# A change to a kernel

A Trainium2 kernel in Tile. Each change is traced through the code before it is run; then its result is given, and at the end why.

## The inputs

From the reference program:

~~~python
kernel_name = 'mk_flamingo_gated_d1_seqx_r4_439fe1'
~~~

The reference program's inputs, by name, type and shape:

~~~text
x: float32 [8, 256, 512]
ctx_2048: float32 [8, 256, 512]
g_xattn: float32 [1]
g_ffn: float32 [1]
L0_xattn_Wq: float32 [1024, 512]
L0_xattn_Wk: float32 [512, 128]
L0_xattn_Wv: float32 [512, 128]
L0_xattn_Wsk: float32 [512, 128]
L0_xattn_Wsv: float32 [512, 128]
L0_xattn_Wo: float32 [512, 512]
L0_ffn_w_router: float32 [512, 128]
L0_ffn_w_gate: float32 [512, 2048]
L0_ffn_w_up: float32 [512, 2048]
L0_ffn_w_down: float32 [256, 512]
L0_ffn_amplitudes: float32 [128, 8, 2]
L0_ffn_expert_scale: float32 [128]
L0_ffn_shared_w_gate: float32 [512, 512]
L0_ffn_shared_w_up: float32 [512, 512]
L0_ffn_shared_w_down: float32 [512, 512]
~~~

## The kernel

This version passes the check below. Parts that the changes do not touch are left out, as marked.

~~~python
from contextlib import ExitStack
from itertools import chain
import concourse.bass as bass
import concourse.tile as tile
from concourse import mybir
from concourse._compat import with_exitstack
from concourse.masks import make_identity
F32 = mybir.dt.float32
I32 = mybir.dt.int32
AF = mybir.ActivationFunctionType
ALU = mybir.AluOpType
AX = mybir.AxisListType
P = 128
B, T, HID = 8, 256, 512
NT = T // P
NC = HID // P
H, HK, D = 32, 8, 16
G = H // HK
NPAIR = HK // 2
Q = 32
NB = T // Q
NW = 3
WIN = 64
COLS = 2 * NW * Q
NK, I = 8, 256
E, TOPK = 128, 4
SI = 512
NSI = SI // P
LN_EPS, EPS = 1e-5, 1e-8
MASKED = 1e32
# ... lines 31 to 54 left out
):
    nc = tc.nc
    const = ctx.enter_context(tc.tile_pool(name="const", bufs=1))
    one = ctx.enter_context(tc.tile_pool(name="one", bufs=1))
    two = ctx.enter_context(tc.tile_pool(name="two", bufs=2))
    three = ctx.enter_context(tc.tile_pool(name="three", bufs=3))
    four = ctx.enter_context(tc.tile_pool(name="four", bufs=4))
    small = ctx.enter_context(tc.tile_pool(name="small", bufs=4))
    PS = bass.MemoryType.PSUM
    ps_sc = ctx.enter_context(tc.tile_pool(name="ps_sc", bufs=4, space=PS))
    ps_one = ctx.enter_context(tc.tile_pool(name="ps_one", bufs=1, space=PS))
    ps_gu = ctx.enter_context(tc.tile_pool(name="ps_gu", bufs=1, space=PS))
    sums = ctx.enter_context(
        tc.tile_pool(name="sums", bufs=1, space=bass.MemoryType.DRAM)
    )
    turns = [0]
    def next_bank(name):
        turns[0] += 1
        return ps_gu.tile([P, 2, T], F32, tag=f"gu{turns[0] % 3}", name=name)
    queue = []
    given = [-1.0]
    now = [0.0]
    GAP = 0.007
    def hold():
        me = object()
        queue.append(me)
        while queue[0] is not me or now[0] < given[0] + GAP:
            yield 0.4
    def give():
        queue.pop(0)
        given[0] = now[0]
    loaded = {}
    def load(b):
        xt = three.tile([P, NT, HID], F32, tag="x", name=f"x_{b}")
        nc.sync.dma_start(xt, x[b].rearrange("(t p) d -> p t d", p=P))
        return xt
    def load_context(b):
        ctT = one.tile([P, NC, T], F32, tag="sT" if b == 1 else "ctT", name=f"ctT_{b}")
        nc.sync.dma_start(ctT, context_t[b].rearrange("(c p) t -> p c t", p=P))
        return ctT
    def weight(src, rows, cols, name, eng):
        t = const.tile([P, rows // P, cols], F32, tag=name, name=name)
        eng.dma_start(t, src.rearrange("(c p) n -> p c n", p=P))
        return t
    loaded[0] = load(0), load_context(0)
    wsk_sb = weight(wsk, HID, HK * D, "wsk", nc.scalar)
    wk_sb = weight(wk, HID, HK * D, "wk", nc.scalar)
    wq_sb = const.tile([P, 2 * NC, HID], F32, tag="wq", name="wq")
    for half, eng in enumerate((nc.scalar, nc.sync)):
        eng.dma_start(
            wq_sb[:, half * NC : (half + 1) * NC, :],
            wq[half * HID : (half + 1) * HID].rearrange("(c p) n -> p c n", p=P),
        )
    wsv_sb = weight(wsv, HID, HK * D, "wsv", nc.scalar)
    wv_sb = weight(wv, HID, HK * D, "wv", nc.sync)
    loaded[1] = load(1), load_context(1)
    ident = const.tile([P, P], F32, tag="ident", name="ident")
    make_identity(nc, ident)
    neghalf = const.tile([P, NT], F32, tag="neghalf", name="neghalf")
    nc.gpsimd.memset(neghalf, -0.5)
    def norm(xt, tiles, name):
        n = len(tiles)
        stats = small.tile([P, NT, 6], F32, tag="stats", name=f"st_{name}")
        mv = small.tile([P, NT, 2], F32, tag="mv", name=f"mv_{name}")
        for j, t in enumerate(tiles):
            nc.vector.bn_stats(stats[:, j, :], xt[:, t, :])
            nc.vector.bn_aggr(mv[:, j, :], stats[:, j, :])
        veps = small.tile([P, NT], F32, tag="veps", name=f"ve_{name}")
        nc.vector.tensor_scalar(veps[:, :n], mv[:, :n, 1], LN_EPS, None, op0=ALU.add)
        rstd = small.tile([P, NT], F32, tag="rstd", name=f"rs_{name}")
        nc.gpsimd.tensor_tensor(rstd[:, :n], veps[:, :n], neghalf[:, :n], ALU.pow)
        def normed():
            xns = []
            for j, t in enumerate(tiles):
                xn = two.tile([P, HID], F32, tag="xn", name=f"xn_{name}_{t}")
                nc.vector.tensor_scalar(
                    xn, xt[:, t, :], mv[:, j, 0:1], rstd[:, j : j + 1],
                    op0=ALU.subtract, op1=ALU.mult,
                )
                xns.append(xn)
            return xns
        return normed
    def transposed(dst, src, t, name, bank):
        pt = bank([P, NC, P], f"tr_{name}_{t}")
        for c in range(NC):
            nc.tensor.transpose(pt[:, c, :], src[:, c * P : (c + 1) * P], ident)
        return lambda: nc.scalar.copy(dst[:, :, t * P : (t + 1) * P], pt)
    first_normed = norm(loaded[0][0], range(NT), "a0")()
    rows_i = const.tile([P, 1], I32, tag="rows_i", name="rows_i")
    nc.gpsimd.iota(rows_i, pattern=[[0, 1]], base=0, channel_multiplier=1)
    odd_i = const.tile([P, 1], I32, tag="odd_i", name="odd_i")
    nc.vector.tensor_scalar(
        odd_i, rows_i, D, D.bit_length() - 1, op0=ALU.bitwise_and, op1=ALU.logical_shift_right
    )
    kmask = const.tile([P, 2], F32, tag="kmask", name="kmask")
# ... lines 150 to 153 left out
    dist = three.tile([P, NPAIR, COLS], F32, tag="pr", name="dist")[:, 0, : NW * Q]
    slope = const.tile([P, 1], F32, tag="slope", name="slope")
# ... lines 156 to 170 left out
    nbias = const.tile([P, HK, NW * Q], F32, tag="nbias", name="nbias")
# ... lines 172 to 175 left out
    vpad = const.tile([P, NT * 2, (2 * HK + 1) * D], F32, tag="vpad", name="vpad")
    nc.gpsimd.memset(vpad.rearrange("p a n -> p (a n)"), 0.0)
    vbd = const.tile([P, P // Q, NT * 2, HK, 2 * D], F32, tag="vbd", name="vbd")
    gates = const.tile([P, 2], F32, tag="gates", name="gates")
    tg = const.tile([P, 2], F32, tag="tg", name="tg")
    wo_sb = const.tile([P, 2, 2, HID], F32, tag="wo", name="wo")
    mix = const.tile([E, NK], F32, tag="mix", name="mix")
    later = {}
    def other_weights():
        nc.sync.dma_start(gates[:, 0:1], g_xattn.partition_broadcast(P))
        nc.sync.dma_start(gates[:, 1:2], g_ffn.partition_broadcast(P))
        wo_v = wo.rearrange("(c kg r) n -> c r kg n", c=4, kg=4)
        for c in range(4):
            nc.sync.dma_start(
                wo_sb[c * 32 : (c + 1) * 32].rearrange("r kh gp n -> r (kh gp) n"), wo_v[c]
            )
        amp = const.tile([E, NK, 2], F32, tag="amp", name="amp")
        nc.sync.dma_start(amp, amplitudes)
        escale = const.tile([E, 1], F32, tag="escale", name="escale")
        nc.sync.dma_start(escale, expert_scale.rearrange("(e o) -> e o", o=1))
        later["wr"] = weight(w_router, HID, E, "wr", nc.sync)
        for i in range(2):
            for g in range(1, 5):
                load_gu(i, g)
        later["wd"] = weight(w_down, I, HID, "wd", nc.sync)
        later["sd"] = weight(sw_down[SI // 2 :], SI // 2, HID, "sd", nc.sync)
        return amp, escale
    def coefficients(amp, escale):
        nc.scalar.activation(tg, gates, AF.Tanh)
        psq = const.tile([E, NK, 2], F32, tag="psq", name="psq")
        nc.gpsimd.tensor_tensor(psq, amp, amp, ALU.mult)
        nc.gpsimd.tensor_tensor(mix, psq[:, :, 0], psq[:, :, 1], ALU.add)
        msum = const.tile([E, 1], F32, tag="msum", name="msum")
        nc.vector.tensor_reduce(msum, mix, AX.X, ALU.add)
        nc.vector.tensor_scalar(msum, msum, EPS, None, op0=ALU.add)
        mrec = const.tile([E, 1], F32, tag="mrec", name="mrec")
        nc.vector.reciprocal(mrec, msum)
        nc.vector.tensor_scalar(mix, mix, mrec, escale, op0=ALU.mult, op1=ALU.mult)
        nc.vector.tensor_scalar(mix, mix, 0.5, None, op0=ALU.mult)
    wgu = {}
    PIECES = NK + 2
    HALF = HID // 2
    scratch = {
        (k, g): sums.tile(
# ... lines 220 to 224 left out
    def load_gu(i, g):
        b, k = divmod(i, PIECES)
        if b >= B or (k >= NK and g > 2):
            return
        t = two.tile(
            [P, 1 if g == 3 else 2, 2, I], F32, tag=f"w{g}", name=f"w{g}_{i}"
        )
        wgu[i, g] = t
        if k >= NK:
            src = (sw_gate if g == 1 else sw_up)[:, (k - NK) * I : (k - NK + 1) * I]
            nc.sync.dma_start(
                t.rearrange("p a c n -> p (a c) n"), src.rearrange("(c p) n -> p c n", p=P)
            )
        elif b == 0:
            src = (w_gate, w_gate, w_up, w_up)[g - 1]
            rows = slice(HALF, HID) if g in (2, 4) else slice(0, HALF)
            nc.sync.dma_start(
                t[:, 0], src[rows, k * I : (k + 1) * I].rearrange("(c p) n -> p c n", p=P)
            )
        else:
            nc.sync.dma_start(t, scratch[k, g])
    def load_down(b, ic):
        wgu[b, "sd", ic] = t = two.tile([P, 1, 2, I], F32, tag="w3", name=f"sd_{b}_{ic}")
        nc.sync.dma_start(
            t.rearrange("p a c n -> p (a c n)"), sw_down[ic * P : (ic + 1) * P, :]
        )
    def after(i, g):
        b, k = divmod(i, PIECES)
        if g < 3:
            load_gu(i + 2, g)
        elif k < NK - 2:
            load_gu(i + 2, g)
        elif g == 3:
            load_down(b, k - (NK - 2))
        else:
            load_gu((b + 1) * PIECES + k - NK + 2, g)
    AFTER, BEFORE = 1.8, 0.8
    projected = {}
    def project(b):
        def own():
            if b > 1:
                yield from hold()
        def bank(shape, name):
            if b > 1:
                return ps_one.tile(shape, F32, tag="one", name=name)
            flat = next_bank(name).rearrange("p a n -> p (a n)")
            if len(shape) == 2:
                return flat[:, : shape[1]]
            if len(shape) == 3:
                return flat.rearrange("p (a n) -> p a n", a=shape[1])
            return flat.rearrange("p (a b n) -> p a b n", a=shape[1], b=shape[2])
        def free():
            if b > 1:
                give()
        if b > 1:
            while b > 2 and b - 3 not in stored:
                yield 0.5
            loaded[b] = load(b), load_context(b)
            yield 16.0
        xt, ctT = loaded[b]
        if b == 0:
            xns = first_normed
        else:
            normed = norm(xt, range(NT), f"a{b}")
            yield 3.0
            xns = normed()
            yield 3.0
        xnT = two.tile([P, NC, T], F32, tag="xo", name=f"xnT_{b}")
        for t in range(NT):
            yield from own()
            evict = transposed(xnT, xns[t], t, f"x{b}", bank)
            yield AFTER
            evict()
            free()
            yield BEFORE
        kT = two.tile([P, 2, 2, T], F32, tag="kT", name=f"kT_{b}")
        yield from own()
        pk = bank([P, 2, T], f"pk_{b}")
        for s, (w_sb, src) in enumerate(((wsk_sb, ctT), (wk_sb, xnT))):
# ... lines 304 to 309 left out
        for par in range(2):
# ... lines 311 to 316 left out
        qT = two.tile([P, NB, G, Q], F32, tag="qT", name=f"qT_{b}")
# ... lines 318 to 333 left out
        projected[b] = kT, qT
        yield from own()
        pv = bank([P, NT, 2, HK * D], f"pv_{b}")
        for t in range(NT):
            for s, (w_sb, src) in enumerate(((wsv_sb, ctT), (wv_sb, xnT))):
                for c in range(NC):
                    nc.tensor.matmul(
                        pv[:, t, s, :], lhsT=src[:, c, t * P : (t + 1) * P], rhs=w_sb[:, c, :],
                        start=(c == 0), stop=(c == NC - 1),
                    )
            yield AFTER
        nc.scalar.copy(
            vpad[:, :, D:].rearrange("p a (k r) -> p a k r", r=2 * D)[:, :, :, :D],
            pv.rearrange("p t s (k d) -> p (t s) k d", d=D),
        )
        free()
        yield BEFORE
    def attention(b):
        kT, qT = projected.pop(b)
        oT = two.tile([P, 2, 2, T], F32, tag="xo", name=f"oT_{b}")
        groups = [
# ... lines 355 to 359 left out
        def seen(row, qb):
            return row.rearrange("p (s k) -> p s k", s=2)[:, :, max(0, NW - 1 - qb) * Q :]
        def score(i):
            par, qb0 = groups[i]
            scs = [
                ps_sc.tile([P, 2 * COLS + P], F32, tag="sc", name=f"sc_{b}_{i}_{p}")
# ... lines 366 to 379 left out
        def soften(i, j, p, scs, pr, nmax, den):
            par, qb0 = groups[i]
            part = seen(pr[:, p, :], qb0 + j)
            n = part.shape[2]
            bias = nbias[:, 2 * p + par, NW * Q - n :]
            nc.vector.tensor_tensor_reduce(
                out=part, in0=seen(scs[p][:, j * COLS : (j + 1) * COLS], qb0 + j),
                in1=bass.AP(
                    tensor=bias.tensor, offset=bias.offset,
                    ap=[list(bias.ap[0]), [0, 2], [1, n]],
                ),
                scale=1.0, scalar=3.0e38, op0=ALU.add, op1=ALU.min,
                accum_out=nmax[:, p : p + 1],
            )
            exps.append((part, nmax[:, p : p + 1], den[:, p : p + 1]))
        def exponentials():
            for part, nmax, den in exps:
                nc.scalar.activation(
                    part, part, AF.Exp, bias=nmax, scale=-1.0, accum_out=den
                )
            exps.clear()
        exps = []
        def divide(i, j, pr, den):
            rden = small.tile([P, NPAIR], F32, tag="rden", name=f"rd_{b}_{i}_{j}")
            nc.vector.reciprocal(rden, den)
            for p in range(NPAIR):
                part = seen(pr[:, p, :], groups[i][1] + j)
                nc.gpsimd.tensor_scalar(
                    part, part, rden[:, p : p + 1], 1.0, op0=ALU.mult, op1=ALU.mult
                )
        def turn(u, pr, pt):
            qb = groups[u // 2][1] + u % 2
            lo = max(0, NW - 1 - qb) * Q
            nc.vector.transpose(
                pt[:, u % 4].rearrange("p c (s k) -> p (c s) k", s=2)[:, :, lo:],
                pr.rearrange("p c (s k) -> p (c s) k", s=2)[:, :, lo:],
            )
# ... lines 417 to 442 left out
        def take(m, scs):
            par, qb0 = groups[2 * m]
            for gp in range(2):
                nc.scalar.copy(
                    oT[:, gp, par, qb0 * Q : qb0 * Q + P], scs[gp][:, 2 * COLS :]
                )
        n = len(groups)
        prs, dens, pts = {}, {}, {}
        for u in range(2 * n + 4):
            i, j = divmod(u, 2)
            if u == 1:
                for qd in range(P // Q):
                    for g in range(G):
                        at = D * (1 - g % 2)
                        nc.sync.dma_start(
                            vbd[g * Q : (g + 1) * Q, qd].rearrange("p a k r -> p a (k r)"),
                            vpad[qd * Q : (qd + 1) * Q, :, at : at + 2 * HK * D],
                        )
            m = i // 2 - 1 if i >= 3 and i % 2 else None
            if j == 0:
                if i < n:
                    scs = score(i)
                elif m is not None:
                    scs = [
                        ps_sc.tile([P, 2 * COLS + P], F32, tag="sc", name=f"sc_{b}_{i}_{p}")
# ... lines 468 to 472 left out
            if i < n:
                prs[u] = three.tile([P, NPAIR, COLS], F32, tag="pr", name=f"pr_{b}_{u}")
                nmax = small.tile([P, NPAIR], F32, tag="nmax", name=f"nm_{b}_{u}")
                dens[u] = small.tile([P, NPAIR], F32, tag="den", name=f"dn_{b}_{u}")
            yield 1.0
            for step, ps in enumerate(((0,), (1,), (2, 3))):
# ... lines 479 to 482 left out
                if step == 0 and 0 <= u - 1 < 2 * n:
                    divide((u - 1) // 2, (u - 1) % 2, prs[u - 1], dens.pop(u - 1))
                if step == 1 and 0 <= u - 2 < 2 * n:
                    k = (u - 2) // 4
                    if (u - 2) % 4 == 0:
                        pts[k] = two.tile(
# ... lines 489 to 491 left out
                if step == 1 and j == 1 and m is not None:
                    take(m, scs)
                    if m == n // 4 - 1:
                        start(tail(b, 0, oT), 0.30, total=37.0)
                if u < 2 * n + 2:
                    yield 1.0 if i < n else 0.8
        start(tail(b, 1, oT), 0.31 if b > 0 else 0.26, total=37.0)
        yield 0.1
    hTs, coef, turned = {}, {}, set()
    sides = {}
    def token_sums(b, hT):
        sT = one.tile([P, NC, T], F32, tag="sT", name=f"sT_{b}").rearrange(
            "p s (c n) -> p s c n", n=P
        )
        a11, a12 = hT[:, : NC // 2, :P], hT[:, NC // 2 :, :P]
        a21, a22 = hT[:, : NC // 2, P:], hT[:, NC // 2 :, P:]
        nc.vector.tensor_add(sT[:, 0], a21, a22)
        nc.vector.tensor_sub(sT[:, 1], sT[:, 0], a11)
        nc.vector.tensor_sub(sT[:, 2], a11, a21)
        nc.vector.tensor_sub(sT[:, 3], a12, sT[:, 1])
        return sT
    def tail(b, t, oT):
        def bank(shape, name):
            return ps_one.tile(shape, F32, tag="one", name=name)
        n = f"{b}_{t}"
        xt, _ = loaded[b]
# ... lines 518 to 521 left out
        po = bank([P, HID], f"po_{n}")
# ... lines 523 to 533 left out
        normed = norm(xt, [t], f"f{b}")
# ... lines 535 to 537 left out
        if t == 0:
            hTs[b] = two.tile([P, NC, T], F32, tag="hT", name=f"hT_{b}")
        hT = hTs[b]
        yield from hold()
        evict = transposed(hT, xn, t, f"f{b}", bank)
        yield 2.5
        evict()
        give()
        yield 2.5
        turned.add((b, t))
        if t == NT - 1 and b > 0:
            sides[b] = token_sums(b, hT)
        yield from hold()
        pl = bank([P, E], f"pl_{n}")
        for c in range(NC):
            nc.tensor.matmul(
                pl, lhsT=hT[:, c, t * P : (t + 1) * P], rhs=later["wr"][:, c, :],
                start=(c == 0), stop=(c == NC - 1),
            )
        yield 3.5
        nmax = small.tile([P, 1], F32, tag="rnm", name=f"rnm_{n}")
        nc.vector.tensor_reduce(nmax, pl, AX.X, ALU.max, negate=True)
        prob = one.tile([P, E + 4], F32, tag="prob", name=f"prob_{n}")
        nc.gpsimd.memset(prob[:, E:], -1.0)
        den = small.tile([P, 1], F32, tag="rdn", name=f"rdn_{n}")
# ... lines 563 to 565 left out
        rden = small.tile([P, 1], F32, tag="rrd", name=f"rrd_{n}")
        nc.vector.reciprocal(rden, den)
        nc.vector.tensor_scalar(prob[:, :E], prob[:, :E], rden, None, op0=ALU.mult)
        top = small.tile([P, 8], F32, tag="top", name=f"top_{n}")
        nc.vector.max(out=top, in_=prob[:, :E])
        tsum = small.tile([P, 1], F32, tag="tsum", name=f"tsum_{n}")
        nc.vector.tensor_reduce(tsum, top[:, :TOPK], AX.X, ALU.add)
        nc.vector.memset(top[:, TOPK:], -1.0)
        rest = one.tile([P, E + 4], F32, tag="rest", name=f"rest_{n}")
# ... lines 575 to 578 left out
        rts = small.tile([P, 1], F32, tag="rts", name=f"rts_{n}")
# ... lines 580 to 585 left out
        selT = one.tile([P, P], F32, tag="selT", name=f"selT_{n}")
# ... lines 587 to 593 left out
        cf = small.tile([P, NK], F32, tag="cf", name=f"cf_{n}")
        nc.vector.tensor_scalar(cf, pc, rts, None, op0=ALU.mult)
        give()
        coef[b, t] = cf
        yield 0.0
    stored = set()
    def tanh(gate, name):
        th = four.tile([P, I], F32, tag="th", name=name)
        nc.scalar.activation(th, gate, AF.Tanh, scale=0.5)
        return th
    def silu2(th, gate):
        nc.vector.scalar_tensor_tensor(
            out=th, in0=th, scalar=1.0, in1=gate, op0=ALU.add, op1=ALU.mult
        )
    def feed_forward(b):
        while b > 0 and b - 1 not in stored:
            yield 0.2
        while (b, 0) not in turned or b > 0 and b not in sides:
            yield 0.2
        hT = hTs[b]
        xt, _ = loaded[b]
        mixed = [one.tile([P, I], F32, tag=f"mixed{t}", name=f"mixed_{b}_{t}") for t in range(NT)]
        ths, ups, todo = {}, {}, []
        def mix_in(k, t):
            th = ths.pop((k, t))
            cf = coef[b, t][:, k : k + 1]
            if k == 0:
                nc.vector.tensor_scalar(mixed[t], th, cf, None, op0=ALU.mult)
            else:
                nc.vector.scalar_tensor_tensor(
                    out=mixed[t], in0=th, scalar=cf, in1=mixed[t], op0=ALU.mult, op1=ALU.add
                )
        def plain(k, t):
            i = b * PIECES + k
            w = [wgu[i, g] for g in range(1, 5)]
            pg = next_bank(f"gu_{b}_{t}_{k}")
            for j, (lower, upper) in enumerate(((w[0], w[1]), (w[2], w[3]))):
                for c in range(NC):
                    nc.tensor.matmul(
                        pg[:, j, :], lhsT=hT[:, c, t * P : (t + 1) * P],
                        rhs=(lower if c < NC // 2 else upper)[:, 0, c % (NC // 2), :],
                        start=(c == 0), stop=(c == NC - 1),
                    )
            def act():
                th = tanh(pg[:, 0, :], f"th_{b}_{t}_{k}")
                yield 0.7
                silu2(th, pg[:, 0, :])
                nc.vector.tensor_mul(th, th, pg[:, 1, :])
                ths[k, t] = th
            todo.append(act())
        def weight_sums(k):
            w = [wgu[k, g] for g in range(1, 5)]
            nc.gpsimd.tensor_sub(w[0][:, 1], w[2][:, 0], w[0][:, 0])
            nc.gpsimd.tensor_sub(w[1][:, 1], w[3][:, 0], w[0][:, 1])
            nc.gpsimd.tensor_sub(w[3][:, 1], w[1][:, 0], w[1][:, 1])
            for g in (1, 2, 4):
                nc.sync.dma_start(scratch[k, g], w[g - 1])
        def last_sum(k):
            w = [wgu[k, g] for g in range(1, 5)]
            nc.gpsimd.tensor_sub(w[2][:, 0], w[3][:, 0], w[2][:, 0])
            nc.sync.dma_start(scratch[k, 3], w[2])
        if b == 0:
            order = [(0, 0), (1, 0), (0, 1), (1, 1)]
            order += [(k, t) for k in range(2, NK) for t in range(NT)]
            for k, t in order:
                while (b, t) not in turned:
                    yield 0.2
                plain(k, t)
                cost = 3.46
                if len(todo) > 1:
                    for step in todo.pop(0):
                        yield step
                        cost -= step
                while len(ths) > 3:
                    mix_in(*next(iter(ths)))
                if t == 0:
                    weight_sums(k)
                yield cost
                if t == 1:
                    last_sum(k)
                    for g in range(1, 5):
                        after(k, g)
            for step in todo.pop():
                yield step
        else:
            sT = sides.pop(b)
            lower, upper = range(NC // 2), range(NC // 2, NC)
            sides_of = {
                1: [hT[:, c, :P] for c in lower],
                2: [hT[:, c, :P] for c in upper],
                3: [sT[:, 3, c, :] for c in lower],
                4: [hT[:, c, P:] for c in upper],
                5: [sT[:, 0, c, :] for c in lower],
                6: [sT[:, 1, c, :] for c in lower],
                7: [sT[:, 2, c, :] for c in lower],
            }
            weights_of = {1: (1, 0), 5: (1, 1), 2: (2, 0), 6: (2, 1), 7: (3, 0), 3: (4, 0), 4: (4, 1)}
        def block(k, m, dst, first=False):
            g, j = weights_of[m]
            w = wgu[b * PIECES + k, g]
            for c in range(NC // 2):
                nc.tensor.matmul(
                    dst, lhsT=sides_of[m][c], rhs=w[:, j, c, :],
                    start=(first and c == 0), stop=(c == NC // 2 - 1), skip_group_check=True,
                )
        odd, even, tiles = {}, {}, {}
        def tmp(pool, tag, k):
            t = tiles[tag, k] = pool.tile([P, I], F32, tag=tag, name=f"{tag}_{b}_{k}")
            return t
        def one_and_five(k):
            odd[k] = next_bank(f"m15_{b}_{k}")
            block(k, 1, odd[k][:, 0, :], first=True)
            block(k, 5, odd[k][:, 1, :])
            after(b * PIECES + k, 1)
        def keep_one_and_five(k):
            nc.scalar.copy(tmp(two, "u", k), odd[k][:, 0, :])
            nc.scalar.copy(tmp(two, "m5", k), odd[k][:, 1, :])
        def seven_and_six(k):
            even[k] = next_bank(f"m76_{b}_{k}")
            block(k, 7, even[k][:, 0, :], first=True)
            block(k, 6, even[k][:, 1, :])
            after(b * PIECES + k, 3)
        def keep_seven(k):
            u, m7 = tiles["u", k], tmp(two, "m7", k)
            nc.scalar.copy(m7, even[k][:, 0, :])
            yield 0.6
            nc.vector.tensor_add(u, u, even[k][:, 1, :])
            nc.gpsimd.tensor_add(m7, m7, u)
            nc.gpsimd.tensor_add(m7, m7, tiles.pop(("m5", k)))
        def two_and_three(k):
            block(k, 2, odd[k][:, 0, :])
            block(k, 3, odd[k][:, 1, :])
            after(b * PIECES + k, 2)
        def first_tile(k):
            bank = odd.pop(k)
            nc.vector.tensor_add(tmp(one, "up0", k), tiles["u", k], bank[:, 1, :])
            th = tanh(bank[:, 0, :], f"th_{b}_0_{k}")
            yield 0.6
            silu2(th, bank[:, 0, :])
            ths[k, 0] = th
        def four(k):
            block(k, 4, even[k][:, 0, :])
            after(b * PIECES + k, 4)
        def second_gate(k):
            gate = tmp(one, "gate1", k)
            nc.vector.tensor_add(gate, tiles.pop(("u", k)), even.pop(k)[:, 0, :])
            yield 0.5
            th = tanh(gate, f"th_{b}_1_{k}")
            yield 0.6
            silu2(th, gate)
            ths[k, 1] = th
        def mix_product(k, t):
            th, up = ths.pop((k, t)), tiles.pop(("m7" if t else "up0", k))
            nc.vector.scalar_tensor_tensor(
                out=th if k else mixed[t], in0=th, scalar=coef[b, t][:, k : k + 1], in1=up,
                op0=ALU.mult, op1=ALU.mult,
            )
            if k:
                nc.gpsimd.tensor_add(mixed[t], mixed[t], th)
        if b > 0:
            for k in range(NK):
                one_and_five(k)
                if k:
                    yield from first_tile(k - 1)
                yield 1.13 if k else 1.73
                if k:
                    four(k - 1)
                keep_one_and_five(k)
                if k:
                    mix_product(k - 1, 0)
                    yield 0.86
                seven_and_six(k)
                if k:
                    yield from second_gate(k - 1)
                yield 0.63 if k else 1.73
                two_and_three(k)
                if k:
                    mix_product(k - 1, 1)
                yield from keep_seven(k)
                yield 1.13
        i = b * PIECES + NK
        shT = one.tile([P, NSI, T], F32, tag="shT", name=f"shT_{b}")
        def act(ic, pg):
            th = tanh(pg[:, 0, :], f"sth_{b}_{ic}")
            yield 0.7
            silu2(th, pg[:, 0, :])
            nc.vector.scalar_tensor_tensor(
                out=shT[:, ic, :], in0=th, scalar=0.5, in1=pg[:, 1, :],
                op0=ALU.mult, op1=ALU.mult,
            )
        last = None
        for ic in range(NSI):
            pg = next_bank(f"ps_{b}_{ic}")
            for j in range(2):
                w = wgu[i + ic // 2, j + 1].rearrange("p a c n -> p (a c) n")
                for c in range(NC):
                    nc.tensor.matmul(
                        pg[:, j, :], lhsT=w[:, c, ic % 2 * P : (ic % 2 + 1) * P],
                        rhs=hT[:, c, :], start=(c == 0), stop=(c == NC - 1),
                    )
                if ic == 0 and b > 0:
                    if j == 0:
                        yield from first_tile(NK - 1)
                        yield 1.13
                        four(NK - 1)
                        mix_product(NK - 1, 0)
                        yield 0.86
                    else:
                        yield from second_gate(NK - 1)
                        yield 0.63
            if ic % 2:
                for g in range(1, 3):
                    after(i + ic // 2, g)
            cost = 3.46 if ic > 0 or b == 0 else 0.0
            if last is not None:
                yield from act(*last)
                cost -= 0.7
            last = ic, pg
            if ic == 1 and b > 0:
                mix_product(NK - 1, 1)
            for kt in list(ths) if b == 0 else ():
                mix_in(*kt)
            yield cost
            if ic == 2:
                pm = next_bank(f"pm_{b}").rearrange("p t (j n) -> p t j n", j=2)
                for t in range(NT):
                    for j in range(2):
                        nc.tensor.transpose(
                            pm[:, t, j, :], mixed[t][:, j * P : (j + 1) * P], ident
                        )
        mT = one.tile([P, NT, 2, P], F32, tag="mT", name=f"mT_{b}")
        nc.scalar.copy(mT, pm)
        late = act(*last)
        for t in range(NT):
            po = next_bank(f"pd_{b}_{t}").rearrange("p a n -> p (a n)")
            down = [wgu[b, "sd", ic].rearrange("p a c n -> p (a c n)") for ic in range(NSI // 2)]
            down += [later["sd"][:, ic, :] for ic in range(NSI // 2)]
            inner = [(shT[:, ic, t * P : (t + 1) * P], down[ic]) for ic in range(NSI)]
            inner[2:2] = [(mT[:, t, j, :], later["wd"][:, j, :]) for j in range(2)]
            cost = 5.2
            for j, (lhsT, rhs) in enumerate(inner):
                if t == 0 and j == NSI:
                    for step in late:
                        yield step
                        cost -= step
                nc.tensor.matmul(
                    po, lhsT=lhsT, rhs=rhs, start=(j == 0), stop=(j == len(inner) - 1)
                )
            if t == NT - 1:
                for k in range(2):
                    load_gu((b + 1) * PIECES + k, 3)
            yield cost
            nc.vector.scalar_tensor_tensor(
                out=xt[:, t, :], in0=po, scalar=tg[:, 1:2], in1=xt[:, t, :],
                op0=ALU.mult, op1=ALU.add,
            )
            nc.sync.dma_start(out[b, t * P : (t + 1) * P, :], xt[:, t, :])
        stored.add(b)
    EARLY, FIRST = -0.2, -0.15
    active = []
    def start(gen, length, at=None, total=8.0):
        active.append([now[0] if at is None else at, gen, length / total])
    def run(until):
        while active:
            item = min(active, key=lambda a: a[0])
            if item[0] >= until:
                return
            now[0] = item[0]
            cost = next(item[1], None)
            if cost is None:
                active.remove(item)
            else:
                item[0] += cost * item[2]
    with tc.manual_schedule():
        chunks = chain(project(0), project(1))
        while 0 not in projected:
            next(chunks)
        coef_in = other_weights()
        for k, _ in enumerate(attention(0)):
            now[0] = FIRST - 0.01 * (72 - k)
            slot, at = divmod(k, 4)
            if at == 0 or (at == 2 and slot < 9):
                next(chunks, None)
            if k == 24:
                coefficients(*coef_in)
            if at % 2 == 0 and active:
                next(active[0][1], None)
        for _ in chunks:
            pass
        now[0] = FIRST
        for b in range(B):
            if b + 1 < B:
                at = b + (EARLY if b > 0 else FIRST)
                run(at)
                start(attention(b + 1), 0.86, at=at, total=74.1)
            run(float(b) if b > 0 else -0.1)
            start(feed_forward(b), b + 1.0 - now[0], total=73.2 if b > 0 else 80.6)
            if b + 2 < B:
                start(project(b + 2), 0.62, at=b + 0.01, total=60.0)
        run(float(B + 1))
_INS = [
    "x", "ctx_2048", "g_xattn", "g_ffn",
# ... lines 896 to 900 left out
def kernel(**inputs):
# ... lines 902 to 906 left out
    for name in _INS:
# ... lines 908 to 914 left out
        args.append(
            nc.dram_tensor(f"in_{name}", a.shape, mybir.dt.from_np(a.dtype), kind="ExternalInput").ap()
        )
    args.append(nc.dram_tensor("out_0", (B, T, HID), F32, kind="ExternalOutput").ap())
# ... lines 919 to 923 left out
~~~

## The check

Each version is built for the chip and then run in the instruction-level simulator with its race detector on. The run must end, and the outputs must be finite and agree with the reference within bounds. A version can fail by a data race, a semaphore race, a deadlock, NaN or inf, wrong values, a read of memory that it has not written, or a refusal by the build. The simulator fills memory that was never written with NaN and refuses most reads of bytes that still belong to an earlier tile. Tile gives a tile its slot at its first write; tiles of one tag take their slots in the order in which the code first writes them, while other ready work may be reordered; a deadlock over slots is found when the kernel is built.

## Change 1, to the kernel above

~~~diff
--- before.py
+++ after.py
@@ -96,11 +96,16 @@
         t = const.tile([P, rows // P, cols], F32, tag=name, name=name)
         eng.dma_start(t, src.rearrange("(c p) n -> p c n", p=P))
         return t
-    loaded[0] = load(0), load_context(0)
+    x_0 = three.tile([P, NT, HID], F32, tag="x", name="x_0")
+    ctT_0 = load_context(0)
     wsk_sb = weight(wsk, HID, HK * D, "wsk", nc.scalar)
-    wk_sb = weight(wk, HID, HK * D, "wk", nc.scalar)
+    for t in range(NT):
+        nc.sync.dma_start(x_0[:, t, :], x[0, t * P : (t + 1) * P, :])
+    loaded[0] = x_0, ctT_0
     wq_sb = const.tile([P, 2 * NC, HID], F32, tag="wq", name="wq")
     for half, eng in enumerate((nc.scalar, nc.sync)):
+        if half:
+            wk_sb = weight(wk, HID, HK * D, "wk", nc.scalar)
         eng.dma_start(
             wq_sb[:, half * NC : (half + 1) * NC, :],
             wq[half * HID : (half + 1) * HID].rearrange("(c p) n -> p c n", p=P),
@@ -139,7 +144,7 @@
         for c in range(NC):
             nc.tensor.transpose(pt[:, c, :], src[:, c * P : (c + 1) * P], ident)
         return lambda: nc.scalar.copy(dst[:, :, t * P : (t + 1) * P], pt)
-    first_normed = norm(loaded[0][0], range(NT), "a0")()
+    first_normed = [norm(loaded[0][0], [t], f"a0_{t}")()[0] for t in range(NT)]
     rows_i = const.tile([P, 1], I32, tag="rows_i", name="rows_i")
     nc.gpsimd.iota(rows_i, pattern=[[0, 1]], base=0, channel_multiplier=1)
     odd_i = const.tile([P, 1], I32, tag="odd_i", name="odd_i")
@@ -194,12 +199,13 @@
         escale = const.tile([E, 1], F32, tag="escale", name="escale")
         nc.sync.dma_start(escale, expert_scale.rearrange("(e o) -> e o", o=1))
         later["wr"] = weight(w_router, HID, E, "wr", nc.sync)
+        return amp, escale
+    def feed_forward_weights():
         for i in range(2):
             for g in range(1, 5):
                 load_gu(i, g)
         later["wd"] = weight(w_down, I, HID, "wd", nc.sync)
         later["sd"] = weight(sw_down[SI // 2 :], SI // 2, HID, "sd", nc.sync)
-        return amp, escale
     def coefficients(amp, escale):
         nc.scalar.activation(tg, gates, AF.Tanh)
         psq = const.tile([E, NK, 2], F32, tag="psq", name="psq")
@@ -260,6 +266,85 @@
             load_gu((b + 1) * PIECES + k - NK + 2, g)
     AFTER, BEFORE = 1.8, 0.8
     projected = {}
+    def project_first():
+        xt, ctT = loaded[0]
+        xnT = two.tile([P, NC, T], F32, tag="xo", name="xnT_0")
+        kT = two.tile([P, 2, 2, T], F32, tag="kT", name="kT_0")
+        qT = two.tile([P, NB, G, Q], F32, tag="qT", name="qT_0")
+        tiles = [slice(t * P, (t + 1) * P) for t in range(NT)]
+        def early(name, parts):
+            bank = ps_sc.tile([P, 512], F32, tag="sc", name=name)
+            return bank.rearrange("p (a n) -> p a n", a=parts)
+        def keys(pk, s, cols):
+            w_sb, src = ((wsk_sb, ctT), (wk_sb, xnT))[s]
+            for c in range(NC):
+                nc.tensor.matmul(
+                    pk[:, s, cols], lhsT=w_sb[:, c, :], rhs=src[:, c, cols],
+                    start=(c == 0), stop=(c == NC - 1),
+                )
+        def put_keys(pk, s, cols):
+            for par in range(2):
+                nc.scalar.activation(
+                    kT[:, par, s, cols], pk[:, s, cols], AF.Copy, scale=kmask[:, par : par + 1]
+                )
+        def queries(pq, g, cols, cs):
+            for c in cs:
+                nc.tensor.matmul(
+                    pq, lhsT=wq_sb[:, c, g * P : (g + 1) * P],
+                    rhs=(ctT if c < NC else xnT)[:, c % NC, cols],
+                    start=(c == 0), stop=(c == 2 * NC - 1),
+                )
+        def put_queries(pq, g, t):
+            blocks = slice(t * NB // NT, (t + 1) * NB // NT)
+            nc.scalar.activation(
+                qT[:, blocks, g, :], pq.rearrange("p (b q) -> p b q", q=Q), AF.Copy, scale=-0.25
+            )
+        pk = early("pk_0", 2)
+        keys(pk, 0, slice(0, T))
+        pqs = [next_bank(f"pq_0_{g}")[:, 0, :P] for g in range(G - 1)]
+        pqs.append(ps_one.tile([P, P], F32, tag="one", name="pq_0_3"))
+        for g in range(G):
+            queries(pqs[g], g, tiles[0], range(NC))
+        put_keys(pk, 0, slice(0, T))
+        transposed(xnT, first_normed[0], 0, "x0", lambda shape, name: early(name, NC))()
+        keys(pk, 1, tiles[0])
+        for g in range(G):
+            queries(pqs[g], g, tiles[0], range(NC, 2 * NC))
+        put_keys(pk, 1, tiles[0])
+        for g in range(G):
+            put_queries(pqs[g], g, 0)
+        projected[0] = kT, qT
+        yield
+        evict = transposed(
+            xnT, first_normed[1], 1, "x0",
+            lambda shape, name: next_bank(name).rearrange("p t (a n) -> p (t a) n", n=P),
+        )
+        yield
+        evict()
+        pk = next_bank("pk_0_1")
+        keys(pk, 1, tiles[1])
+        yield
+        put_keys(pk, 1, tiles[1])
+        pv = next_bank("pv_0").rearrange("p t (s n) -> p t s n", s=2)
+        for t in range(NT):
+            for s, (w_sb, src) in enumerate(((wsv_sb, ctT), (wv_sb, xnT))):
+                for c in range(NC):
+                    nc.tensor.matmul(
+                        pv[:, t, s, :], lhsT=src[:, c, tiles[t]], rhs=w_sb[:, c, :],
+                        start=(c == 0), stop=(c == NC - 1),
+                    )
+            yield
+        put_values(pv)
+        for g in range(G):
+            pq = next_bank(f"pq_0_{g}_1")[:, 0, :P]
+            queries(pq, g, tiles[1], range(2 * NC))
+            yield
+            put_queries(pq, g, 1)
+    def put_values(pv):
+        nc.scalar.copy(
+            vpad[:, :, D:].rearrange("p a (k r) -> p a k r", r=2 * D)[:, :, :, :D],
+            pv.rearrange("p t s (k d) -> p (t s) k d", d=D),
+        )
     def project(b):
         def own():
             if b > 1:
@@ -282,13 +367,10 @@
             loaded[b] = load(b), load_context(b)
             yield 16.0
         xt, ctT = loaded[b]
-        if b == 0:
-            xns = first_normed
-        else:
-            normed = norm(xt, range(NT), f"a{b}")
-            yield 3.0
-            xns = normed()
-            yield 3.0
+        normed = norm(xt, range(NT), f"a{b}")
+        yield 3.0
+        xns = normed()
+        yield 3.0
         xnT = two.tile([P, NC, T], F32, tag="xo", name=f"xnT_{b}")
         for t in range(NT):
             yield from own()
@@ -342,10 +424,7 @@
                         start=(c == 0), stop=(c == NC - 1),
                     )
             yield AFTER
-        nc.scalar.copy(
-            vpad[:, :, D:].rearrange("p a (k r) -> p a k r", r=2 * D)[:, :, :, :D],
-            pv.rearrange("p t s (k d) -> p (t s) k d", d=D),
-        )
+        put_values(pv)
         free()
         yield BEFORE
     def attention(b):
@@ -450,7 +529,7 @@
         prs, dens, pts = {}, {}, {}
         for u in range(2 * n + 4):
             i, j = divmod(u, 2)
-            if u == 1:
+            if u == (1 if b > 0 else 2):
                 for qd in range(P // Q):
                     for g in range(G):
                         at = D * (1 - g % 2)
@@ -480,9 +559,9 @@
                 for p in ps:
                     if i < n:
                         soften(i, j, p, scs, prs[u], nmax, dens[u])
-                if step == 0 and 0 <= u - 1 < 2 * n:
+                if step == (0 if b > 0 else 1) and 0 <= u - 1 < 2 * n:
                     divide((u - 1) // 2, (u - 1) % 2, prs[u - 1], dens.pop(u - 1))
-                if step == 1 and 0 <= u - 2 < 2 * n:
+                if step == (1 if b > 0 else 2) and 0 <= u - 2 < 2 * n:
                     k = (u - 2) // 4
                     if (u - 2) % 4 == 0:
                         pts[k] = two.tile(
@@ -495,7 +574,7 @@
                         start(tail(b, 0, oT), 0.30, total=37.0)
                 if u < 2 * n + 2:
                     yield 1.0 if i < n else 0.8
-        start(tail(b, 1, oT), 0.31 if b > 0 else 0.26, total=37.0)
+        start(tail(b, 1, oT), 0.31 if b > 0 else 0.18, total=37.0)
         yield 0.1
     hTs, coef, turned = {}, {}, set()
     sides = {}
@@ -545,7 +624,7 @@
         give()
         yield 2.5
         turned.add((b, t))
-        if t == NT - 1 and b > 0:
+        if t == NT - 1:
             sides[b] = token_sums(b, hT)
         yield from hold()
         pl = bank([P, E], f"pl_{n}")
@@ -608,86 +687,36 @@
     def feed_forward(b):
         while b > 0 and b - 1 not in stored:
             yield 0.2
-        while (b, 0) not in turned or b > 0 and b not in sides:
+        while b not in sides:
             yield 0.2
         hT = hTs[b]
         xt, _ = loaded[b]
         mixed = [one.tile([P, I], F32, tag=f"mixed{t}", name=f"mixed_{b}_{t}") for t in range(NT)]
-        ths, ups, todo = {}, {}, []
-        def mix_in(k, t):
-            th = ths.pop((k, t))
-            cf = coef[b, t][:, k : k + 1]
-            if k == 0:
-                nc.vector.tensor_scalar(mixed[t], th, cf, None, op0=ALU.mult)
+        ths = {}
+        def sub(k, which):
+            w = [wgu[k, g] for g in range(1, 5)]
+            if which == 1:
+                nc.vector.tensor_sub(w[0][:, 1], w[2][:, 0], w[0][:, 0])
+            elif which == 3:
+                nc.vector.tensor_sub(w[2][:, 0], w[3][:, 0], w[2][:, 0])
             else:
-                nc.vector.scalar_tensor_tensor(
-                    out=mixed[t], in0=th, scalar=cf, in1=mixed[t], op0=ALU.mult, op1=ALU.add
-                )
-        def plain(k, t):
-            i = b * PIECES + k
-            w = [wgu[i, g] for g in range(1, 5)]
-            pg = next_bank(f"gu_{b}_{t}_{k}")
-            for j, (lower, upper) in enumerate(((w[0], w[1]), (w[2], w[3]))):
-                for c in range(NC):
-                    nc.tensor.matmul(
-                        pg[:, j, :], lhsT=hT[:, c, t * P : (t + 1) * P],
-                        rhs=(lower if c < NC // 2 else upper)[:, 0, c % (NC // 2), :],
-                        start=(c == 0), stop=(c == NC - 1),
-                    )
-            def act():
-                th = tanh(pg[:, 0, :], f"th_{b}_{t}_{k}")
-                yield 0.7
-                silu2(th, pg[:, 0, :])
-                nc.vector.tensor_mul(th, th, pg[:, 1, :])
-                ths[k, t] = th
-            todo.append(act())
-        def weight_sums(k):
-            w = [wgu[k, g] for g in range(1, 5)]
-            nc.gpsimd.tensor_sub(w[0][:, 1], w[2][:, 0], w[0][:, 0])
-            nc.gpsimd.tensor_sub(w[1][:, 1], w[3][:, 0], w[0][:, 1])
-            nc.gpsimd.tensor_sub(w[3][:, 1], w[1][:, 0], w[1][:, 1])
-            for g in (1, 2, 4):
-                nc.sync.dma_start(scratch[k, g], w[g - 1])
-        def last_sum(k):
-            w = [wgu[k, g] for g in range(1, 5)]
-            nc.gpsimd.tensor_sub(w[2][:, 0], w[3][:, 0], w[2][:, 0])
-            nc.sync.dma_start(scratch[k, 3], w[2])
-        if b == 0:
-            order = [(0, 0), (1, 0), (0, 1), (1, 1)]
-            order += [(k, t) for k in range(2, NK) for t in range(NT)]
-            for k, t in order:
-                while (b, t) not in turned:
-                    yield 0.2
-                plain(k, t)
-                cost = 3.46
-                if len(todo) > 1:
-                    for step in todo.pop(0):
-                        yield step
-                        cost -= step
-                while len(ths) > 3:
-                    mix_in(*next(iter(ths)))
-                if t == 0:
-                    weight_sums(k)
-                yield cost
-                if t == 1:
-                    last_sum(k)
-                    for g in range(1, 5):
-                        after(k, g)
-            for step in todo.pop():
-                yield step
-        else:
-            sT = sides.pop(b)
-            lower, upper = range(NC // 2), range(NC // 2, NC)
-            sides_of = {
-                1: [hT[:, c, :P] for c in lower],
-                2: [hT[:, c, :P] for c in upper],
-                3: [sT[:, 3, c, :] for c in lower],
-                4: [hT[:, c, P:] for c in upper],
-                5: [sT[:, 0, c, :] for c in lower],
-                6: [sT[:, 1, c, :] for c in lower],
-                7: [sT[:, 2, c, :] for c in lower],
-            }
-            weights_of = {1: (1, 0), 5: (1, 1), 2: (2, 0), 6: (2, 1), 7: (3, 0), 3: (4, 0), 4: (4, 1)}
+                nc.gpsimd.tensor_sub(w[1][:, 1], w[3][:, 0], w[0][:, 1])
+                nc.gpsimd.tensor_sub(w[3][:, 1], w[1][:, 0], w[1][:, 1])
+        def keep(k, *groups):
+            for g in groups:
+                nc.sync.dma_start(scratch[k, g], wgu[k, g])
+        sT = sides.pop(b)
+        lower, upper = range(NC // 2), range(NC // 2, NC)
+        sides_of = {
+            1: [hT[:, c, :P] for c in lower],
+            2: [hT[:, c, :P] for c in upper],
+            3: [sT[:, 3, c, :] for c in lower],
+            4: [hT[:, c, P:] for c in upper],
+            5: [sT[:, 0, c, :] for c in lower],
+            6: [sT[:, 1, c, :] for c in lower],
+            7: [sT[:, 2, c, :] for c in lower],
+        }
+        weights_of = {1: (1, 0), 5: (1, 1), 2: (2, 0), 6: (2, 1), 7: (3, 0), 3: (4, 0), 4: (4, 1)}
         def block(k, m, dst, first=False):
             g, j = weights_of[m]
             w = wgu[b * PIECES + k, g]
@@ -750,27 +779,45 @@
             )
             if k:
                 nc.gpsimd.tensor_add(mixed[t], mixed[t], th)
-        if b > 0:
-            for k in range(NK):
-                one_and_five(k)
-                if k:
-                    yield from first_tile(k - 1)
-                yield 1.13 if k else 1.73
-                if k:
-                    four(k - 1)
-                keep_one_and_five(k)
-                if k:
-                    mix_product(k - 1, 0)
-                    yield 0.86
-                seven_and_six(k)
-                if k:
-                    yield from second_gate(k - 1)
-                yield 0.63 if k else 1.73
-                two_and_three(k)
-                if k:
-                    mix_product(k - 1, 1)
-                yield from keep_seven(k)
-                yield 1.13
+        first = b == 0
+        if first:
+            for which in (1, 3, 2):
+                sub(0, which)
+            keep(0, 1)
+        for k in range(NK):
+            more = first and k + 1 < NK
+            one_and_five(k)
+            if first:
+                keep(k, 3)
+            if k:
+                yield from first_tile(k - 1)
+            yield 1.13 if k else 1.73
+            if k:
+                four(k - 1)
+            keep_one_and_five(k)
+            if k:
+                mix_product(k - 1, 0)
+                yield 0.86
+            if first:
+                keep(k, 2)
+            seven_and_six(k)
+            if k:
+                yield from second_gate(k - 1)
+            if more:
+                sub(k + 1, 1)
+            yield 0.63 if k else 1.73
+            if first:
+                keep(k, 4)
+            two_and_three(k)
+            if k:
+                mix_product(k - 1, 1)
+            yield from keep_seven(k)
+            if more:
+                sub(k + 1, 3)
+                sub(k + 1, 2)
+            yield 1.13
+            if more:
+                keep(k + 1, 1)
         i = b * PIECES + NK
         shT = one.tile([P, NSI, T], F32, tag="shT", name=f"shT_{b}")
         def act(ic, pg):
@@ -791,7 +838,7 @@
                         pg[:, j, :], lhsT=w[:, c, ic % 2 * P : (ic % 2 + 1) * P],
                         rhs=hT[:, c, :], start=(c == 0), stop=(c == NC - 1),
                     )
-                if ic == 0 and b > 0:
+                if ic == 0:
                     if j == 0:
                         yield from first_tile(NK - 1)
                         yield 1.13
@@ -804,15 +851,13 @@
             if ic % 2:
                 for g in range(1, 3):
                     after(i + ic // 2, g)
-            cost = 3.46 if ic > 0 or b == 0 else 0.0
+            cost = 3.46 if ic > 0 else 0.0
             if last is not None:
                 yield from act(*last)
                 cost -= 0.7
             last = ic, pg
-            if ic == 1 and b > 0:
+            if ic == 1:
                 mix_product(NK - 1, 1)
-            for kt in list(ths) if b == 0 else ():
-                mix_in(*kt)
             yield cost
             if ic == 2:
                 pm = next_bank(f"pm_{b}").rearrange("p t (j n) -> p t j n", j=2)
@@ -824,25 +869,32 @@
         mT = one.tile([P, NT, 2, P], F32, tag="mT", name=f"mT_{b}")
         nc.scalar.copy(mT, pm)
         late = act(*last)
+        down = [wgu[b, "sd", ic].rearrange("p a c n -> p (a c n)") for ic in range(NSI // 2)]
+        down += [later["sd"][:, ic, :] for ic in range(NSI // 2)]
+        pds = []
         for t in range(NT):
             po = next_bank(f"pd_{b}_{t}").rearrange("p a n -> p (a n)")
-            down = [wgu[b, "sd", ic].rearrange("p a c n -> p (a c n)") for ic in range(NSI // 2)]
-            down += [later["sd"][:, ic, :] for ic in range(NSI // 2)]
-            inner = [(shT[:, ic, t * P : (t + 1) * P], down[ic]) for ic in range(NSI)]
-            inner[2:2] = [(mT[:, t, j, :], later["wd"][:, j, :]) for j in range(2)]
-            cost = 5.2
+            pds.append(po)
+            for ic in range(NSI // 2):
+                nc.tensor.matmul(
+                    po, lhsT=shT[:, ic, t * P : (t + 1) * P], rhs=down[ic],
+                    start=(ic == 0), stop=False,
+                )
+        for k in range(2):
+            load_gu((b + 1) * PIECES + k, 3)
+        cost = 3.46
+        for step in late:
+            yield step
+            cost -= step
+        yield cost
+        for t, po in enumerate(pds):
+            inner = [(mT[:, t, j, :], later["wd"][:, j, :]) for j in range(2)]
+            inner += [
+                (shT[:, ic, t * P : (t + 1) * P], down[ic]) for ic in range(NSI // 2, NSI)
+            ]
             for j, (lhsT, rhs) in enumerate(inner):
-                if t == 0 and j == NSI:
-                    for step in late:
-                        yield step
-                        cost -= step
-                nc.tensor.matmul(
-                    po, lhsT=lhsT, rhs=rhs, start=(j == 0), stop=(j == len(inner) - 1)
-                )
-            if t == NT - 1:
-                for k in range(2):
-                    load_gu((b + 1) * PIECES + k, 3)
-            yield cost
+                nc.tensor.matmul(po, lhsT=lhsT, rhs=rhs, start=False, stop=(j == len(inner) - 1))
+            yield 3.46
             nc.vector.scalar_tensor_tensor(
                 out=xt[:, t, :], in0=po, scalar=tg[:, 1:2], in1=xt[:, t, :],
                 op0=ALU.mult, op1=ALU.add,
@@ -865,15 +917,16 @@
             else:
                 item[0] += cost * item[2]
     with tc.manual_schedule():
-        chunks = chain(project(0), project(1))
-        while 0 not in projected:
-            next(chunks)
+        chunks = chain(project_first(), project(1))
+        next(chunks)
         coef_in = other_weights()
         for k, _ in enumerate(attention(0)):
             now[0] = FIRST - 0.01 * (72 - k)
             slot, at = divmod(k, 4)
-            if at == 0 or (at == 2 and slot < 9):
+            if k < 4 or at in ((0, 2) if slot < 2 else (1, 3)):
                 next(chunks, None)
+            if k == 16:
+                feed_forward_weights()
             if k == 24:
                 coefficients(*coef_in)
             if at % 2 == 0 and active:
@@ -886,8 +939,13 @@
                 at = b + (EARLY if b > 0 else FIRST)
                 run(at)
                 start(attention(b + 1), 0.86, at=at, total=74.1)
-            run(float(b) if b > 0 else -0.1)
-            start(feed_forward(b), b + 1.0 - now[0], total=73.2 if b > 0 else 80.6)
+            at = float(b) if b > 0 else FIRST
+            run(at)
+            while b == 0 and b not in sides:
+                at += 0.01
+                run(at)
+            now[0] = at
+            start(feed_forward(b), b + 1.0 - now[0], total=73.2)
             if b + 2 < B:
                 start(project(b + 2), 0.62, at=b + 0.01, total=60.0)
         run(float(B + 1))
~~~

### Trace

1. The diff, in order.
   - Prologue: `x_0` comes in two sync DMAs; `wk` and `wsk` loads move on the scalar queue.
   - `first_normed`: one `norm` per tile (tags stats, mv, veps, rstd, xn).
   - `other_weights` is split; `feed_forward_weights` runs at k == 16.
   - `project_first` is new: tags sc, gu0-2, one, xo, kT, qT. `put_values` is factored out, and `project` loses its b == 0 arm.
   - `attention(0)`: the vbd DMA moves to u == 2, divide to step 1, turn to step 2, and tail(0,1) has length 0.18.
   - `token_sums` now runs for b == 0 (tag sT).
   - `feed_forward(0)` uses the seven-product path with `sub` and `keep`; wgu tags w1-w4, DRAM `scratch`.
   - Down projection: two open banks in two passes. Driver: new stepping and start time.

2. Names and first reads. `neghalf`, `ident`, `kmask`, `wk_sb` and `wq_sb` are all made before `chunks` is first advanced. Each `norm(..., [t], ...)` uses j = 0 columns and `xt[:, t, :]`, loaded by its own DMA. xn has two slots for the two tiles; their transposes come in the first chunk and at k = 0, while project(1) allocates its xn later. This closes.

3. PSUM in `project_first`. sc tiles are 2*192+128 = 512 fp32, the size of `early`. `pk_0` and the transpose take two of four sc slots. `pqs` take turns 1, 2, 3 (gu1, gu2, gu0) plus "one". Do open groups share a bank? Each `pqs[g]` opens at c = 0 and continues at c = 4..7 in its own bank, with no other start there. In `pk_0`, group s=0 has stopped before s=1 begins; a start clears bits, not data, by the Trainium skill's PSUM page, so finished sums stay. The next `next_bank` calls (gu1 transpose, gu2 pk, gu0 pv, then pq) follow the evictions of the earlier users.

4. Shapes. The transpose view `p t (a n) -> p (t a) n` turns [128,2,256] into [128,4,128]. pv becomes [128,2,2,128]. pq has 128 columns, viewed as 4 blocks of 32, matching `qT[:, 0:4, g, :]` or `4:8`. Activations reading PSUM and writing SBUF are legal on ScalarE. The old key and query lines are left out, so the scale -0.25 and the context-first order of wq cannot be compared with them. They agree with D = 16, with the `scale=-1.0` Exp, and with wsk/ctT first.

5. Chunk timing in attention(0), four yields per u. k=0 transposes tile 1; k=1 evicts and makes keys; k=2 and k=3 make pv; k=4 runs `put_values` and the first query; k=6, 9, 11 and 13 finish the queries. Is vpad written before vbd reads it? u == 2 follows k = 7, so yes. The first three trips otherwise use early groups. `groups` is left out, but `take` writes 4 blocks for two groups and tail 0 starts at m = 1, which places tile-1 queries at u = 8, after k = 31; qT's last write is at k = 13. project(1) starts there, so its `put_values` on vpad follows the vbd DMA of k near 8.

6. xo slots. First writes: xnT_0, then xnT_1 (k about 19), then oT_0 at u = 7 (k about 30). xnT_0's last reader is at k = 11, so oT_0 finds a slot released by earlier code.

7. Attention delays. pr has 3 slots: `soften` at u needs pr of u-3, whose turn is at step 2 of u-1, already emitted. For m = 0 the values belong to u = 6 or later, and its last turn (unit 3) is at u = 5. Divide one step later only gives the exponentials more time.

8. Tag sT, bufs 1, also holds ctT_1. Does sT_0 get written before project(1) finishes reading? tail(0,1) starts only at the end of attention(0), the loop steps only `active[0]` (tail(0,0)), and `for _ in chunks: pass` drains project(1) before `run`. So ctT_1's readers come first. Then sT_1: attention(1) runs -0.15 to 0.71 and its tail's sums come later still, while feed_forward(0) issues its last sT read at about 45.8/73.2 of a span from about -0.05 to 1, near 0.61. The slot is free in program order.

9. Does `token_sums(0)` see both halves of hT? tail(0,0) starts near -0.26 and is stepped by hand, so its evict precedes tail(0,1), which starts at -0.15. `sides` gates feed_forward. Are `coef` keys present? `mix_product(0,0)` lies about 6.9 units (0.1) after start and `(0,1)` about 9.5 units (0.13); tail(0,1) has at most roughly 0.09 left after the sums. project(2) does not hold until 22 units past 0.01. This closes with some margin, though parts of tail are left out.

10. Strassen weights. Old: w0b = w2-w0, w1b = w3-w0b, w3b = w1-w1b, w2 = w3-w2. New order 1, 3, 2: sub 1 reads w2 before sub 3 overwrites it, and sub 2 does not use w2. All are SBUF operations. Sub(k+1,1) needs wgu[k+1,4]: `four(k-1)` in the same trip issued that load; k = 0 uses preloaded pieces. At k = 7 `more` is false, and sub(7) ran at k = 6.

11. Keeps against slot reuse. keep(k,1) precedes `one_and_five(k)` and its `after`; keep(k,3) precedes `seven_and_six`; keep(k,2) precedes `two_and_three`; keep(k,4) precedes `four(k)` of the next trip. At k = 6 and 7 `after(.,3)` puts sd_0_0 and sd_0_1 in w3 after those keeps. scratch[0,4] is written in trip 0 and read by load_gu(10,4) in trip 7. Every wait points at earlier code, so no cycle follows.

12. Down projection. Banks from ps_0: A, B, C, pm = A, ps_3 = B, pd_0 = C, pd_1 = A. ps_2 was consumed at ic = 3, pm is copied to mT before pd_1, and `late` uses B. Each pd has one start; passes cover shT 0,1, then mT, shT 2,3, six terms as before. load_gu(.,3) comes after both reads of the sd tiles.

13. Space: no new SBUF tag appears, and PSUM stays at 4+1+3 = 8 banks. The riskiest new access is sT_0 in the slot of ctT_1, closed by `for _ in chunks: pass`; next is the coefficient lookup, closed by tail lengths. No fault was found, so a pass is forecast, with the hidden tail and query lines as remaining doubt.

Verdict before the run: it passes the check (chance of passing: 80 in 100).

### Result

The version passed the check.

## Why change 1 passed

A near version deadlocked:

~~~text
DeadlockException: Deadlock detected!
Tile sc_0_0_3_300 (needed by I-304, InstMatmult from kernel.py::448) is waiting for a slot of tag 'sc' of pool 'ps_sc' (bufs=4); all of that tag's slots are held by pk_0_225, sc_0_0_0_297, sc_0_0_1_298, sc_0_0_2_299.
If the tiles on a line above must be live at the same time, raise bufs= for their tag or give some of them another tag.
  line 973, in kernel: with tile.TileContext(nc) as tc:
~~~

From that version to this one (the hunks that bear on the fault; one other is left out):

~~~diff
--- before.py
+++ after.py
@@ -273,8 +273,8 @@
         qT = two.tile([P, NB, G, Q], F32, tag="qT", name="qT_0")
         tiles = [slice(t * P, (t + 1) * P) for t in range(NT)]
-        def bank(name, shape):
-            flat = ps_sc.tile([P, 512], F32, tag="sc", name=name)
-            return flat.rearrange("p (a n) -> p a n", a=shape) if shape else flat
-        def keys(s, cols):
+        def early(name, parts):
+            bank = ps_sc.tile([P, 512], F32, tag="sc", name=name)
+            return bank.rearrange("p (a n) -> p a n", a=parts)
+        def keys(pk, s, cols):
             w_sb, src = ((wsk_sb, ctT), (wk_sb, xnT))[s]
             for c in range(NC):
@@ -283,5 +283,5 @@
                     start=(c == 0), stop=(c == NC - 1),
                 )
-        def put_keys(s, cols):
+        def put_keys(pk, s, cols):
             for par in range(2):
                 nc.scalar.activation(
@@ -300,26 +300,30 @@
                 qT[:, blocks, g, :], pq.rearrange("p (b q) -> p b q", q=Q), AF.Copy, scale=-0.25
             )
-        pk = bank("pk_0", 2)
-        keys(0, slice(0, T))
+        pk = early("pk_0", 2)
+        keys(pk, 0, slice(0, T))
         pqs = [next_bank(f"pq_0_{g}")[:, 0, :P] for g in range(G - 1)]
         pqs.append(ps_one.tile([P, P], F32, tag="one", name="pq_0_3"))
         for g in range(G):
             queries(pqs[g], g, tiles[0], range(NC))
-        put_keys(0, slice(0, T))
-        transposed(xnT, first_normed[0], 0, "x0", lambda shape, name: bank(name, NC))()
-        keys(1, tiles[0])
+        put_keys(pk, 0, slice(0, T))
+        transposed(xnT, first_normed[0], 0, "x0", lambda shape, name: early(name, NC))()
+        keys(pk, 1, tiles[0])
         for g in range(G):
             queries(pqs[g], g, tiles[0], range(NC, 2 * NC))
-        put_keys(1, tiles[0])
+        put_keys(pk, 1, tiles[0])
         for g in range(G):
             put_queries(pqs[g], g, 0)
         projected[0] = kT, qT
         yield
-        evict = transposed(xnT, first_normed[1], 1, "x0", lambda shape, name: bank(name, NC))
+        evict = transposed(
+            xnT, first_normed[1], 1, "x0",
+            lambda shape, name: next_bank(name).rearrange("p t (a n) -> p (t a) n", n=P),
+        )
         yield
         evict()
-        keys(1, tiles[1])
+        pk = next_bank("pk_0_1")
+        keys(pk, 1, tiles[1])
         yield
-        put_keys(1, tiles[1])
+        put_keys(pk, 1, tiles[1])
         pv = next_bank("pv_0").rearrange("p t (s n) -> p t s n", s=2)
         for t in range(NT):
~~~

The easiest place to break was `ps_sc`: it has `bufs=4`, and group 0 of `attention(0)` opens four `sc` tiles, `sc_0_0_0` to `sc_0_0_3`. Any prologue tile still live there leaves only three.

The near version shows this. It kept one `pk` in `sc`, and its last users, `keys(1, tiles[1])` and `put_keys(1, tiles[1])`, came chunks later, after `score(0)` had been issued. The message lists the holders as `pk_0_225` and the first three score tiles, with `sc_0_0_3_300` waiting. Freeing `pk_0` required tile 1 of `xnT`, whose transpose bank was also tagged `sc` there. By the given rule that tiles of one tag are first written in code order, that bank came behind `sc_0_0_3`. This closing of the cycle is likely; the message names only the waiting tile and the holders.

In the passing version the `early` tiles finish before the first `yield`: `put_keys(pk, 1, tiles[0])` is the last reader of `pk_0`, and the tile-0 transpose is evicted at once. The driver's `next(chunks)` issues all of that before `attention(0)` starts. Later work uses other tags: the transpose takes `next_bank(name)`, and `pk = next_bank("pk_0_1")` rebinds `pk`. The deciding rule, that at least one of the four tiles holding slots must be able to finish without the waiting fifth tile, comes from the message and the code.

On a chip. No chip run of this version is shown, and a pass in the simulator leaves that open.

The trace in hindsight. The forecast was right, but the decisive risk was only half closed. Step 3 notes that the early tiles "take two of four sc slots" and closes the `gu` turns, without setting `pk_0`'s last reader against the four score tiles. Step 13 ranks `sT` as riskiest instead.

Step 9 is false in "tail(0,0) starts near -0.26": m = 1 means u = 11, step 1, after k = 45, so `now` is -0.15 - 0.27 = -0.42. It is also slightly off in "tail(0,1), which starts at -0.15": that `start` runs after k = 73, where `now` is -0.15 + 0.01 = -0.14. Its order conclusion stands. Step 1 is false in saying that the `wsk` load moves: its line is unchanged and still first on the scalar queue, and only `wk` moves, behind the first half of `wq`.

Steps 5, 7 and 9 rest partly on left-out lines (`groups`, `tail`); step 4 left the query scale open. The pass settles those doubts for the simulator, including the coefficient lookup and the reused `sT` slot.

To carry over. When prologue work borrows a tag whose next user opens as many tiles as `bufs`, check that every borrowed tile's last reader is issued before that user, and that none of its remaining work needs the same tag.
